# A change to a kernel

A Trainium2 kernel in raw Bass. Each change is traced through the code before it is run; then its result is given, and at the end why.

## The inputs

The reference program's inputs, by name, type and shape:

~~~text
x: float32 [8, 256, 256]
ctx_1024: float32 [8, 77, 256]
L0_attn_mem: float32 [64, 256]
L0_attn_wq: float32 [256, 256]
L0_attn_wk: float32 [256, 256]
L0_attn_wv: float32 [256, 256]
L0_attn_wo: float32 [256, 256]
L0_attn_w1: float32 [1024, 256]
L0_attn_b1: float32 [1024]
L0_attn_w2: float32 [256, 1024]
L0_attn_b2: float32 [256]
L0_attn_lin1: float32 [256, 256]
L0_attn_lin2: float32 [256, 256]
L0_attn_alpha: float32 []
L0_attn_theta: float32 []
L0_xattn_Wq: float32 [256, 256]
L0_xattn_bq: float32 [256]
L0_xattn_Wk: float32 [256, 256]
L0_xattn_bk: float32 [256]
L0_xattn_Wv: float32 [256, 256]
L0_xattn_bv: float32 [256]
L0_xattn_Wo: float32 [256, 256]
L0_xattn_bo: float32 [256]
L0_ffn_router_w: float32 [256, 8]
L0_ffn_router_b: float32 [8]
L0_ffn_routed_w1: float32 [8, 256, 128]
L0_ffn_routed_w3: float32 [8, 256, 128]
L0_ffn_routed_w2: float32 [8, 128, 256]
L0_ffn_shared_w1: float32 [2, 256, 128]
L0_ffn_shared_w3: float32 [2, 256, 128]
L0_ffn_shared_w2: float32 [2, 128, 256]
L1_attn_q_proj: float32 [16, 256, 16]
L1_attn_k_proj: float32 [16, 256, 16]
L1_attn_v_proj: float32 [16, 256, 16]
L1_attn_q_bias: float32 [16, 1, 16]
L1_attn_k_bias: float32 [16, 1, 16]
L1_attn_v_bias: float32 [16, 1, 16]
L1_attn_ln1_g: float32 [256]
L1_attn_ln1_b: float32 [256]
L1_attn_ln2_g: float32 [256]
L1_attn_ln2_b: float32 [256]
L1_attn_ff1_w: float32 [256, 512]
L1_attn_ff1_b: float32 [512]
L1_attn_ff2_w: float32 [512, 256]
L1_attn_ff2_b: float32 [256]
L1_xattn_Wq1: float32 [16, 256, 16]
L1_xattn_bq1: float32 [16, 16]
L1_xattn_Wk1: float32 [16, 256, 16]
L1_xattn_bk1: float32 [16, 16]
L1_xattn_Wv1: float32 [16, 256, 16]
L1_xattn_bv1: float32 [16, 16]
L1_xattn_Wo1: float32 [256, 256]
L1_xattn_bo1: float32 [256]
L1_xattn_Wq2: float32 [16, 256, 16]
L1_xattn_bq2: float32 [16, 16]
L1_xattn_Wk2: float32 [16, 256, 16]
L1_xattn_bk2: float32 [16, 16]
L1_xattn_Wv2: float32 [16, 256, 16]
L1_xattn_bv2: float32 [16, 16]
L1_xattn_Wo2: float32 [256, 256]
L1_xattn_bo2: float32 [256]
L1_ffn_kernel: bfloat16 [256, 256]
L1_ffn_input_scale: float32 [1]
L1_ffn_kernel_scale: float32 [1]
L1_ffn_bias: bfloat16 [256]
L2_attn_w_qkv: float32 [192, 256]
L2_attn_w_out: float32 [256, 64]
L2_xattn_Wq: float32 [256, 256]
L2_xattn_bq: float32 [256]
L2_xattn_Wk: float32 [256, 256]
L2_xattn_bk: float32 [256]
L2_xattn_Wv: float32 [256, 256]
L2_xattn_bv: float32 [256]
L2_xattn_Wo: float32 [256, 256]
L2_xattn_bo: float32 [256]
L2_ffn_gamma_x: float32 [256]
L2_ffn_gamma_slot: float32 [256]
L2_ffn_slot_embeds: float32 [8, 128, 256]
L2_ffn_w1: float32 [256, 1024]
L2_ffn_w2: float32 [1024, 256]
L3_attn_Wa: float32 [256, 256]
L3_attn_ba: float32 [256]
L3_attn_Wb: float32 [256, 256]
L3_attn_bb: float32 [256]
L3_attn_Wc: float32 [256, 256]
L3_attn_bc: float32 [256]
L3_attn_gamma: float32 [256]
L3_attn_beta: float32 [256]
L3_attn_h0: float32 [1, 256]
L3_xattn_fm_w: float32 [16, 16]
L3_xattn_fm_b: float32 [16]
L3_xattn_fc_w: float32 [256, 512]
L3_xattn_fc_b: float32 [256]
L3_ffn_cn_w1: float32 [256, 256]
L3_ffn_cn_b1: float32 [256]
L3_ffn_cn_w2: float32 [256, 128]
L3_ffn_cn_b2: float32 [128]
L3_ffn_cn_w3: float32 [128, 64]
L3_ffn_cn_b3: float32 [64]
L3_ffn_cn_w4: float32 [64, 1]
L3_ffn_cn_b4: float32 [1]
L3_ffn_gc_w1: float32 [256, 128]
L3_ffn_gc_b1: float32 [128]
L3_ffn_gc_w2: float32 [128, 64]
L3_ffn_gc_b2: float32 [64]
L3_ffn_gc_w3: float32 [64, 1]
L3_ffn_gc_b3: float32 [1]
L3_ffn_adaptive_range: float32 [1]
~~~

## The kernel

This version passes the check below. Parts that the changes do not touch are left out, as marked.

~~~python
from contextlib import ExitStack
import concourse.bass as bass
from concourse import mybir
F32 = mybir.dt.float32
BF16 = mybir.dt.bfloat16
U32 = mybir.dt.uint32
I32 = mybir.dt.int32
ALU = mybir.AluOpType
ACT = mybir.ActivationFunctionType
AX = mybir.AxisListType.X
P = 128
B, SEQ, D = 8, 256, 256
# ... lines 13 to 29 left out
PACKS = {
# ... lines 31 to 34 left out
    "L1_attn": [("wq", KC * H * PAD), ("wk", KC * H * PAD), ("wv", KC * H * VW), ("ff1", KC * FF),
# ... lines 36 to 47 left out
ROWS = {
# ... lines 49 to 51 left out
    "L1_attn": [("bv", H * VW), ("ff2b", D)],
# ... lines 53 to 59 left out
SPREAD = {"L1_attn": ["ln1_g", "ln1_b", "ln2_g", "ln2_b"]}
# ... lines 61 to 73 left out
    at, out = 0, {}
# ... lines 75 to 80 left out
class SignalPool:
    def __init__(self, nc, ctx):
        self.nc, self.ctx, self.sems, self.raised, self.own = nc, ctx, {}, {}, {}
    def called(self, stage, name):
        if name in COMMON:
            return name
        own = self.own.setdefault(stage, {})
# ... lines 88 to 94 left out
class Signals:
    def __init__(self, pool, stage, trips, lanes, ahead=(), **per):
        self.stage, self.trips, self.lanes, self.per = stage, trips, lanes, per
        at = {n: pool.called(stage, n) for n in per}
        self.sems = {n: pool.lanes(at[n], lanes) for n in per}
        self.before = [(sem, value) for n in ("done", "zT") if n in pool.sems
                       for sem, value in zip(pool.sems[n], pool.raised[n]) if value]
        self.base = {n: list(pool.raised[at[n]]) for n in per}
        for n, k in per.items():
            for lane in range(lanes):
                pool.raised[at[n]][lane] += trips * k + (n in ahead)
        self.ends = [pool.raised["done"][lane] for lane in (0, 1)]
    def up(self, name, lane=0):
        return self.sems[name][lane], 1
    def at(self, name, lane, trip, n):
        k = self.per[name]
        assert n <= k, (self.stage, name, n, k)
        return self.sems[name][lane], trip * k + (self.base[name][lane] + n)
class Chain:
    def __init__(self, eng, sig, lane, trip):
        self.eng, self.sig, self.lane, self.trip, self.n = eng, sig, lane, trip, 0
# ... lines 116 to 119 left out
    def close(self):
        assert self.n == self.sig.per["dve_step"], (self.sig.stage, self.n)
# ... lines 122 to 126 left out
        self.tensor, self.size, self.at = tensor, size, 0
# ... lines 128 to 142 left out
def enter(k, eng, sig):
    for sem, value in sig.before:
        eng.wait_ge(sem, value)
    sem, value = k.loaded[sig.stage]
# ... lines 147 to 150 left out
def x_of(k, trip, lane, lanes=2):
# ... lines 152 to 156 left out
def w_of(k, stage, name, rows=None):
    at, n = k.pack[stage][name]
    ap = k.slot[stage][:, at:at + n]
    return ap if rows is None else ap.rearrange("p (r n) -> p r n", r=rows)
def row_of(k, stage, name):
    at, n = k.rows[stage][name]
    return k.rowslot[stage][0:1, at:at + n]
def spread_of(k, stage, name):
    at, n = k.spread[stage][name]
    return k.slot[stage][:, at:at + n]
def col_of(k, name, c=0, parts=P):
    at, _ = k.colpos[name]
# ... lines 169 to 173 left out
    at, n = k.maskpos[name]
# ... lines 175 to 179 left out
    link(dve.tensor_scalar(y.bitcast(I32), v.bitcast(I32), -0.5, RSQRT_GUESS, ALU.mult, ALU.add))
    for _ in range(3):
        link(dve.scalar_tensor_tensor(t, y, -0.5, y, ALU.mult, ALU.mult))
        link(dve.tensor_tensor(t, t, v, ALU.mult))
        link(dve.scalar_tensor_tensor(y, t, 1.5, y, ALU.add, ALU.mult))
def layernorm(k, ch, src, dst, st):
    v = k.nc.vector
    for t in (0, 1):
        ins = v.bn_stats(st[:, 6 * t:6 * t + 6], src[:, t, :])
    ch.link(ins)
    hold(k, ch.eng, "vector")
    for t in (0, 1):
        ins = v.bn_aggr(st[:, 12 + 2 * t:14 + 2 * t], st[:, 6 * t:6 * t + 6])
    ch.link(ins)
    ch.link(v.tensor_scalar(st[:, 16:18], st[:, 13:16:2], LN_EPS, None, ALU.add))
    rsqrt(k, ch.link, st[:, 18:20], st[:, 16:18], st[:, 20:22])
    for t in (0, 1):
        ins = v.tensor_scalar(dst[:, t, :], src[:, t, :], st[:, 12 + 2 * t:13 + 2 * t], st[:, 18 + t:19 + t],
# ... lines 198 to 204 stand in the diff
    dve.wait_ge(*sig.at("done", lane, trip, 0))
    hold(k, dve, "vector")
    for t in (0, 1):
        k.nc.vector.bn_stats(k.stats[:, bass.ds((tile + t) * 6, 6)], k.xs[:, bass.ds(tile + t, 1), :].squeeze(1))
def norms_vector(k, dve, s):
    v = k.nc.vector
    ch = Chain(dve, s.sig, 0, 0)
    hold(k, dve, "vector")
    of = lambda t: k.stats[:, 6 * (SPARE + t):6 * (SPARE + t + 1)]
    for t in range(TILES - s.fresh, TILES):
        ins = v.bn_stats(of(t), k.xs[:, SPARE + t, :])
    ch.link(ins)
    hold(k, dve, "vector")
    for t in range(TILES):
        ins = v.bn_aggr(k.norm[:, t, :], of(t))
    ch.link(ins)
    ch.link(v.tensor_scalar(k.var, k.norm[:, 0:TILES, 1:2].rearrange("p t o -> p (t o)"), LN_EPS, None, ALU.add))
    rsqrt(k, ch.link, k.rstd[:, 0:TILES], k.var, k.newton)
# ... lines 223 to 227 left out
        ins = k.nc.vector.tensor_scalar(dst[:, t, :], x[:, t, :], norm[:, t, 0:1], rstd[:, t:t + 1], ALU.subtract,
                                        ALU.mult)
# ... lines 230 to 237 left out
    for lane, buf in enumerate(bufs):
        next_z_vector(k, sig, lane, 0, buf)
def later_z_vector(k, dve, sig, bufs, trip):
    for lane, buf in enumerate(bufs):
# ... lines 242 to 253 left out
        ins = k.nc.tensor.matmul(out, lhsT, rhs, start=start and i == 0, stop=i == n - 1)
    if row is not None:
        ins = k.nc.tensor.matmul(out, k.ones[0:1, 0:out.shape[0]], row, start=False, stop=True)
# ... lines 257 to 263 left out
def attention(kind, p="", width=HD, scale=0.25, topk=False):
    return Bag(p=p, rounds=SELF if kind == "self" else CROSS, causal=kind == "self", width=width,
               ones=width < PAD, vw=width + (width < PAD), nk=P if kind == "self" else CTX, scale=scale, topk=topk)
def attention_signals(a):
    n = len(a.rounds)
    per = {"s_ps": 2 * n, "s_sb": 2 * n, "prob": 2 * n}
    if a.topk:
# ... lines 271 to 273 left out
def attention_buffers(c, a, buf):
    nkb = 2 if a.causal else 1
    buf.qT = c.take(HC, SEQ)
    buf.kT = c.take(HC, 4 * (SEQ if a.causal else CTX))
    buf.v = c.take(nkb, H * a.vw)
    buf.s = c.take(4, 512)
    buf.probT = c.take(4, 512)
    buf.raw = c.take(HC, P)
    buf.o = c.take(2, H * a.width)
    if a.width == HD:
        buf.oT = buf.raw.rearrange("p c q -> p (c q)").rearrange("p (c q) -> p c q", c=H * HD // P)
    else:
        buf.oT = c.take(H * a.width // P, SEQ)
    buf.m, buf.rec, buf.sums = c.take(H), c.take(H), c.take(H)
    if a.topk:
        buf.left = c.take(4, 512)
        buf.top = c.take(H, 4 * 8)
# ... lines 291 to 293 left out
def scores_tensor(k, pe, sig, lane, trip, a, buf, r, banks_):
# ... lines 295 to 301 left out
    for b in banks_:
# ... lines 303 to 307 left out
        keys = cut(buf.kT[:, c, :], head=4)[:, h0:h0 + n, 0:nkb * a.nk]
# ... lines 309 to 312 left out
        ins = k.nc.tensor.matmul(out, buf.qT[:, c, t * P:(t + 1) * P], keys, start=not a.causal, stop=True,
# ... lines 314 to 320 left out
def max_vector(k, dve, sig, lane, trip, ch, a, buf, r, half, lo):
    v = k.nc.vector
    s_ps, s_sb, at = half_views(k, lane, a, buf, r, lo)
    dve.wait_ge(*sig.at("left" if a.topk else a.p + "s_ps", lane, trip, 2 * r + half + 1))
    if not a.topk:
# ... lines 326 to 343 left out
    s_ps, s_sb, at = half_views(k, lane, a, buf, r, lo)
# ... lines 345 to 357 left out
    s_ps, s_sb, at = half_views(k, lane, a, buf, r, lo)
# ... lines 359 to 363 left out
        ins = k.nc.scalar.activation(s_sb[:, h, :], s_ps[:, h, :], ACT.Exp, scale=a.scale, bias=m)
# ... lines 365 to 368 left out
    k.nc.scalar.activation(s_sb, s_sb, ACT.Exp, scale=a.scale).then_inc(*sig.up(a.p + "prob", lane))
# ... lines 370 to 374 left out
def probs_tensor(k, pe, sig, lane, trip, a, buf, r):
    t, chunks, nkb = a.rounds[r]
    pe.wait_ge(*(sig.at(a.p + "kept", lane, trip, r + 1) if a.topk else sig.at(a.p + "prob", lane, trip, 2 * r + 2)))
# ... lines 378 to 382 left out
def probsT_scalar(k, act, sig, lane, trip, a, buf, r):
# ... lines 384 to 388 left out
    if a.topk:
# ... lines 390 to 419 left out
    at, n = chunks[0], len(chunks)
# ... lines 421 to 424 left out
    pe.wait_ge(*sig.at(a.p + "raw", lane, trip, r + 1))
    for c in a.rounds[r][1]:
        ins = k.nc.tensor.transpose(bank(k, lane, 1)[:, c * P:(c + 1) * P], buf.raw[:, c, :], k.ident[:, :])
    ins.then_inc(*sig.up(a.p + "back_ps", lane))
def outputs_vector(k, dve, sig, lane, trip, ch, a, buf, r):
    v = k.nc.vector
    t, chunks, nkb = a.rounds[r]
    at, n = 4 * chunks[0], 4 * len(chunks)
    e = a.width
    rec = buf.rec[:, 0:n]
    dve.wait_ge(*sig.at(a.p + "back_ps", lane, trip, r + 1))
    view = bank(k, lane, 1).rearrange("p (h e) -> p h e", h=H)[:, at:at + n, :]
    sums = view[:, :, e:e + 1] if a.ones else buf.sums[:, 0:n].unsqueeze(2)
    ch.link(v.reciprocal(rec.unsqueeze(2), sums))
    v.tensor_tensor(buf.o[:, t, at * e:(at + n) * e].rearrange("p (h e) -> p h e", h=n), view[:, :, 0:e],
                    rec.unsqueeze(2).broadcast_to([P, n, e]), ALU.mult).then_inc(*sig.up(a.p + "o", lane))
def attention_units(a):
    n = len(a.rounds)
# ... lines 443 to 451 stand in the diff
            scores_tensor(k, pe, sig, lane, trip, a, buf, r, (2, 3)).then_inc(*sig.up(a.p + "s_ps", lane))
        if before is not None:
            back_tensor(k, pe, sig, lane, trip, a, buf, before)
        if r is not None:
            scores_tensor(k, pe, sig, lane, trip, a, buf, r, (0,))
        if turned is not None:
# ... lines 458 to 464 stand in the diff
        if a.topk and r is not None:
            left_scalar(k, act, sig, lane, trip, a, bufs[lane], r, *HALVES[0])
            shifted_probs_scalar(k, act, sig, lane, trip, a, bufs[lane], r, *HALVES[0])
        elif r is not None:
            probs_scalar(k, act, sig, lane, trip, a, bufs[lane], r, *HALVES[0])
        if turned is not None:
# ... lines 471 to 486 stand in the diff
            shift_vector(k, dve, sig, lane, trip, a, buf, r, *HALVES[0])
        if turned is not None and not a.topk:
            probsT_vector(k, dve, sig, other, trip, a, bufs[other], turned)
        if r is not None:
            max_vector(k, dve, sig, lane, trip, ch, a, buf, r, *HALVES[1])
            if not a.topk:
                shift_vector(k, dve, sig, lane, trip, a, buf, r, *HALVES[1])
def oT_tensor(k, pe, sig, lane, trip, a, buf):
    pe.wait_ge(*sig.at(a.p + "o", lane, trip, len(a.rounds)))
    for c in range(H * a.width // P):
        for t in (0, 1):
            at = (2 * c + t) * P
            ins = k.nc.tensor.transpose(bank(k, lane, 2 + at // 512)[:, at % 512:at % 512 + P],
                                        buf.o[:, t, c * P:(c + 1) * P], k.ident[:, :])
    ins.then_inc(*sig.up(a.p + "oT_ps", lane))
def oT_scalar(k, act, sig, lane, trip, a, buf):
    n = H * a.width // 256
    act.wait_ge(*sig.at(a.p + "oT_ps", lane, trip, 1))
    k.nc.scalar.activation(buf.oT.rearrange("p c t -> p (c t)"), banks(k, lane, 2, n).rearrange("p b f -> p (b f)"),
                           ACT.Copy).then_inc(*sig.up(a.p + "oT", lane))
def out_tensor(k, pe, sig, lane, trip, a, buf, w, row, kc=KC):
    pe.wait_ge(*sig.at(a.p + "oT", lane, trip, 1))
    for t in (0, 1):
        ins = proj_token(k, bank(k, lane, 0)[:, t * D:(t + 1) * D], buf.oT, t * P, w, row, kc)
    ins.then_inc(*sig.up("out_ps", lane))
def residual_vector(k, dve, sig, lane, trip, i=0):
# ... lines 513 to 517 left out
def zT_tensor(k, pe, sig, trip, bufs, at=1):
    for lane, buf in enumerate(bufs):
        pe.wait_ge(*sig.at("z", lane, trip, 1))
        transpose_z_tensor(k, pe, sig, lane, trip, buf.z, bank(k, lane, at)).then_inc(*sig.up("zT_ps", lane))
def zT_scalar(k, act, sig, trip, bufs, at=1):
    for lane, buf in enumerate(bufs):
# ... lines 524 to 528 left out
    bufs = []
    for _ in range(lanes):
        bufs.append(Bag(z=c.take(2, D), zT=c.take(KC, SEQ), st=c.take(22)))
    return c, bufs
def cross_qkv_tensor(k, pe, sig, lane, trip, a, buf, stage, n=""):
    pe.wait_ge(*sig.at("zT" + n.replace("1", ""), lane, trip, 1))
    pe.wait_ge(*sig.at("ctx", lane, trip, 1))
    if n != "2":
        pe.wait_ge(*sig.at("done", lane, trip, 0))
    wq, wk, wv = (w_of(k, stage, w + n, KC) for w in ("wq", "wk", "wv"))
    for c in range(HC):
        proj_feature(k, bank(k, lane, c // 2)[:, c % 2 * SEQ:(c % 2 + 1) * SEQ], wq, buf.zT, c * P, P)
    for c in range(HC):
        proj_feature(k, bank(k, lane, 2)[:, c * P:c * P + CTX], wk, buf.ctxT, c * P, P)
    products(k, bank(k, lane, 3)[0:CTX, 0:H * VW], [(buf.ctxT[:, c, :], wv[:, c, :]) for c in range(KC)],
             row_of(k, stage, "bv" + n)).then_inc(*sig.up(a.p + "qkv_ps", lane))
def q_scalar(k, act, sig, lane, trip, a, buf, bq):
    act.wait_ge(*sig.at(a.p + "qkv_ps", lane, trip, 1))
    for c in range(HC):
        ins = k.nc.scalar.activation(buf.qT[:, c, :], bank(k, lane, c // 2)[:, c % 2 * SEQ:(c % 2 + 1) * SEQ],
                                     ACT.Identity, bias=col_of(k, bq, c))
    ins.then_inc(*sig.up(a.p + "q", lane))
def cross_kv_vector(k, dve, sig, lane, trip, a, buf, bk):
    v = k.nc.vector
    dve.wait_ge(*sig.at(a.p + "qkv_ps", lane, trip, 1))
    at, _ = k.colpos[bk]
    for i in range(4):
        rows = slice(PAD * i, PAD * (i + 1))
# ... lines 557 to 565 stand in the diff
    k.nc.gpsimd.tensor_copy(buf.ctxT, k.ctxT[:, :, bass.ts(trip * 2 + lane, CTX)]).then_inc(*sig.up("ctx", lane))
def xattn_plan(k, stage, topk):
    a = attention("cross", topk=topk)
    c, bufs = lane_buffers(k)
    for buf in bufs:
        buf.ctxT = c.take(KC, CTX)
        attention_buffers(c, a, buf)
    more = {"kept": 2} if topk else {}
    norms = norms_plan(k, stage)
    sig = Signals(k.signals, stage, B // 2, 2, AHEAD, z=1, zT_ps=1, zT=1, ctx=1, qkv_ps=1, q=1, kv=1, oT_ps=1, oT=1,
                  out_ps=1, done=1, dve_step=k.steps[stage], **attention_signals(a), **more)
    return Bag(norms=norms, a=a, bufs=bufs, sig=sig, stage=stage)
def xattn_tensor(k, pe, s):
# ... lines 579 to 587 stand in the diff
        for lane, buf in enumerate(s.bufs):
            out_tensor(k, pe, s.sig, lane, trip, s.a, buf, w_of(k, s.stage, "wo", KC), row_of(k, s.stage, "bo"))
def xattn_scalar(k, act, s):
# ... lines 591 to 614 stand in the diff
        for ch in chains:
            ch.close()
def xattn_gpsimd(k, pool, s):
    enter(k, pool, s.sig)
    with pool.Fori(0, s.sig.trips) as trip:
        for lane, buf in enumerate(s.bufs):
            context_gpsimd(k, pool, s.sig, lane, trip, buf)
def memory_plan(k):
    c = Carve(k.arena, k.arena_size)
    buf = Bag(zT_all=c.take(KC, B * SEQ + MEM), z_all=c.take((TILES + 1) * D), swa_all=c.take((TILES + 1) * D),
              kT_mem=c.take(KC, MEM), v_mem=c.take(SH * SVW), dw1=c.take(KC, HID), dw2=c.take(HID // P, D),
              db1=c.take(HID // P), db2=c.take(D), keep=c.take(1))
    start = c.at
    def window_buffers():
        s = c.take(4, SEQ)
        return Bag(z=c.take(2, D), zT=c.take(KC, SEQ), qT=c.take(KC, SEQ), kT=c.take(KC, SEQ), v=c.take(2, SH * SVW),
                   s=s, probT=c.take(2, 512), o=s[:, 0, :], oT=s[:, 1, :].rearrange("p (c q) -> p c q", c=KC),
                   m=c.take(8))
    def gradient_buffers():
# ... lines 634 to 641 left out
        c.at = start
# ... lines 643 to 659 left out
    sig = lambda trips, lanes, **per: Signals(k.signals, "L0_attn", trips, lanes, **per)
    norms = norms_plan(k, "L0_attn")
    return Bag(
        buf=buf, norms=norms, first=sig(1, 2, done=1),
# ... lines 664 to 669 left out
class WindowTile:
    def __init__(self, k, shared, buf, t):
        self.t = t
        if t == "mem":
            self.rows, self.mask, self.q = MEM, "swam", slice(0, MEM)
            self.keys = [(shared.kT_mem, slice(0, MEM), MEM, shared.v_mem)]
        elif t == 0:
            self.rows, self.mask, self.q = P, "swa0", slice(0, P)
            self.keys = [(shared.kT_mem, slice(0, MEM), MEM, shared.v_mem), (buf.kT, slice(0, P), P, buf.v[:, 0, :])]
        else:
            self.rows, self.mask, self.q = P, "swa1", slice(P, SEQ)
            self.keys = [(buf.kT, slice(0, P), P, buf.v[:, 0, :]), (buf.kT, slice(P, SEQ), P, buf.v[:, 1, :])]
        self.nk = sum(n for _, _, n, _ in self.keys)
# ... lines 683 to 702 left out
        ins = products(k, bank(k, lane, 3 - 3 * t)[0:min(n, P), 0:SH * SVW],
                       [(zT[:, c, t * P:t * P + min(n, P)], wv[:, c, :]) for c in range(KC)],
                       row_of(k, "L0_attn", "v1"))
    ins.then_inc(*sig.up("qkv_ps", lane))
def window_scores_tensor(k, pe, sig, lane, buf, trip, r, w):
# ... lines 708 to 717 left out
    for c in (0, 1):
        for i in (0, 1):
            at = c * SEQ
            half = slice(SD_ * i, SD_ * (i + 1))
            for kT, cols, nk, _ in w.keys:
                ins = mm(bank(k, lane, 1 + i)[0:w.rows, at:at + nk], buf.qT[half, c, w.q], kT[half, c, cols],
# ... lines 724 to 726 left out
def window_probs_tensor(k, pe, sig, lane, buf, trip, r, w):
    pe.wait_ge(*sig.at("prob", lane, trip, r + 1))
    hold(k, pe, "tensor")
    for c in (0, 1):
        for i in (0, 1):
            at = 0
            for kb, (_, _, nk, _) in enumerate(w.keys):
# ... lines 734 to 738 left out
def window_outputs_tensor(k, pe, sig, lane, buf, trip, r, w):
    pe.wait_ge(*sig.at("probT_a", lane, trip, r + 1))
    for c in (0, 1):
        for i in (0, 1):
            h = 2 * c + i
            for kb, (_, _, nk, v) in enumerate(w.keys):
                s = 2 * c + kb
                ins = k.nc.tensor.matmul(bank(k, lane, 1)[0:w.rows, h * SVW:(h + 1) * SVW],
                                         buf.probT[0:nk, i, s * P:s * P + w.rows], v[0:nk, h * SVW:(h + 1) * SVW],
                                         start=kb == 0, stop=kb == len(w.keys) - 1)
# ... lines 749 to 752 left out
        ins = k.nc.tensor.transpose(bank(k, lane, 2)[:, c * P:c * P + w.rows], buf.o[0:w.rows, c * P:(c + 1) * P],
                                    k.ident[0:w.rows, 0:w.rows])
# ... lines 755 to 762 left out
def window_tensor(k, pe, sig, shared, bufs, trip, mem=False):
# ... lines 764 to 766 left out
        for lane, buf in lanes:
            window_zT_tensor(k, pe, sig, lane, buf, trip)
    for lane, buf in lanes:
# ... lines 770 to 775 left out
def window_scalar(k, act, sig, shared, bufs, trip, mem=False):
# ... lines 777 to 780 left out
        for lane, buf in lanes:
            act.wait_ge(*sig.at("zT_ps", lane, trip, 1))
            a(buf.zT.rearrange("p c t -> p (c t)"), bank(k, lane, 0), ACT.Copy).then_inc(*sig.up("zT", lane))
    for lane, buf in lanes:
# ... lines 785 to 788 left out
    for r in range(len(tiles[0])):
        for lane, buf in lanes:
# ... lines 791 to 793 left out
        for lane, buf in lanes:
            w = tiles[lane][r]
            act.wait_ge(*sig.at("probT_ps", lane, trip, r + 1))
            for kb, (_, _, nk, _) in enumerate(w.keys):
# ... lines 798 to 800 left out
        for lane, buf in lanes:
# ... lines 802 to 805 left out
def window_vector(k, dve, sig, shared, bufs, trip, mem=False):
# ... lines 807 to 809 left out
    chains = [Chain(dve, sig, lane, trip) for lane, _ in lanes]
    n, rows = (MEM, MEM) if mem else (SEQ, P)
    if not mem:
        for lane, buf in lanes:
            ln_vector(k, dve, sig, lane, trip, buf)
    for lane, buf in lanes:
        dve.wait_ge(*sig.at("qkv_ps", lane, trip, 1))
        kT, vv = (shared.kT_mem, shared.v_mem.unsqueeze(1)) if mem else (buf.kT, buf.v)
        v.tensor_copy(kT[:, :, 0:n], bank(k, lane, 2).rearrange("p (c q) -> p c q", c=KC)[:, :, 0:n])
# ... lines 819 to 822 left out
        for lane, buf in lanes:
# ... lines 824 to 830 left out
        for lane, buf in lanes:
# ... lines 832 to 838 left out
        for lane, buf in lanes:
# ... lines 840 to 848 left out
    for lane, buf in lanes:
# ... lines 850 to 855 left out
    for lane, buf in enumerate(bufs):
        pool.wait_ge(*sig.at("zT", lane, trip, 1))
        hold(k, pool, "gpsimd")
        at = trip * 2 + lane
# ... lines 860 to 864 left out
        ins = products(k, bank(k, lane, i)[0:rows, :],
                       [(g.zT[:, c, 0:rows], w_of(k, "L0_attn", "w1T", KC)[:, c, i * 512:(i + 1) * 512])
                        for c in range(KC)], row_of(k, "L0_attn", "b1")[:, i * 512:(i + 1) * 512])
# ... lines 868 to 871 left out
        ins = k.nc.tensor.transpose(bank(k, lane, 2 + c // 4)[:, c % 4 * P:c % 4 * P + rows],
                                    g.a[0:rows, c * P:(c + 1) * P], k.ident[0:rows, 0:rows])
# ... lines 874 to 882 left out
        ins = k.nc.tensor.transpose(bank(k, lane, 1)[:, c * P:c * P + rows], g.e[0:rows, c * P:(c + 1) * P],
                                    k.ident[0:rows, 0:rows])
# ... lines 885 to 888 left out
        ins = products(k, bank(k, lane, 2 + i)[0:rows, :],
                       [(g.eT[:, c, 0:rows], w_of(k, "L0_attn", "w2", KC)[:, c, i * 512:(i + 1) * 512])
                        for c in range(KC)])
# ... lines 892 to 895 left out
        ins = k.nc.tensor.matmul(bank(k, lane, c // 2)[:, c % 2 * D:(c % 2 + 1) * D], g.a[0:rows, c * P:(c + 1) * P],
                                 g.e[0:rows, :])
# ... lines 898 to 914 left out
        for lane, g in enumerate(grads):
# ... lines 916 to 919 left out
    for lane, g in lanes:
# ... lines 921 to 923 left out
    for lane, g in lanes:
# ... lines 925 to 927 left out
    for lane, g in lanes:
# ... lines 929 to 931 left out
def grad_vector(k, dve, sig, shared, grads, trip, rows, mem=False):
    v = k.nc.vector
    lanes = list(enumerate(grads))
    chains = [Chain(dve, sig, lane, trip) for lane, _ in lanes]
# ... lines 936 to 941 left out
    for lane, g in lanes:
# ... lines 943 to 945 left out
    for lane, g in lanes:
# ... lines 947 to 951 left out
    for lane, g in lanes:
# ... lines 953 to 961 left out
    for lane, g in lanes:
# ... lines 963 to 965 left out
    for lane, g in lanes:
# ... lines 967 to 969 left out
    for lane, g in lanes:
# ... lines 971 to 973 left out
    for lane, g in lanes:
# ... lines 975 to 979 left out
def grad_gpsimd(k, pool, sig, shared, grads, trip, rows, mem=False):
    copy = k.nc.gpsimd.tensor_copy
    for lane, g in enumerate(grads):
# ... lines 983 to 996 left out
    at, n = k.colpos["L0_attn_b1"]
# ... lines 998 to 1002 left out
        ins = v.tensor_scalar(grad, grad, theta[0:parts], None, ALU.mult)
# ... lines 1004 to 1006 left out
        ins = v.scalar_tensor_tensor(grad, p, keep[0:parts], grad, ALU.mult, ALU.subtract)
# ... lines 1008 to 1019 left out
        ins = proj_token(k, bank(k, lane, 1)[:, t * D:(t + 1) * D], m.aT, t * P, shared.dw2, shared.db2[0:1, :],
                         HID // P)
# ... lines 1022 to 1030 left out
        ins = proj_token(k, bank(k, lane, 3)[:, t * D:(t + 1) * D], m.omT, t * P, w_of(k, "L0_attn", "lin2", KC))
# ... lines 1032 to 1120 left out
def L0_attn_vector(k, dve, s, x_loaded, const_loaded, n_const):
# ... lines 1122 to 1128 left out
    norms_vector(k, dve, s.norms)
# ... lines 1130 to 1157 left out
def experts_plan(k):
# ... lines 1159 to 1163 left out
    norms = norms_plan(k, "L0_ffn")
    sig = Signals(k.signals, "L0_ffn", B // 2, 2, z=1, zT_ps=1, zT=1, router_ps=1, logit=1, gate=1, h_ps=E_ALL,
                  th=E_ALL, aT=E_ALL, out_ps=E_ROUTED + 1, added=E_ROUTED, done=1, dve_step=k.steps["L0_ffn"])
    return Bag(bufs=bufs, norms=norms, sig=sig)
# ... lines 1168 to 1270 left out
def L0_ffn_vector(k, dve, s):
    enter(k, dve, s.sig)
    norms_vector(k, dve, s.norms)
# ... lines 1274 to 1297 left out
def self_qk_tensor(k, pe, sig, lane, trip, a, buf, stage, left, n=""):
    pe.wait_ge(*sig.at("zT", lane, trip, 1))
    pe.wait_ge(*sig.at(left, lane, trip, 0))
    for i, w in enumerate((w_of(k, stage, "wq" + n, KC), w_of(k, stage, "wk" + n, KC))):
# ... lines 1302 to 1305 left out
def self_v_tensor(k, pe, sig, lane, trip, a, buf, stage, n=""):
    pe.wait_ge(*sig.at(a.p + "q", lane, trip, 1))
    for t in (0, 1):
        ins = proj_token(k, bank(k, lane, t)[:, 0:H * VW], buf.zT, t * P, w_of(k, stage, "wv" + n, KC),
                         row_of(k, stage, "bv" + n))
    ins.then_inc(*sig.up(a.p + "v_ps", lane))
def self_kv_vector(k, dve, sig, lane, trip, a, buf, bk):
# ... lines 1313 to 1315 left out
    for i in range(4):
        rows = slice(PAD * i, PAD * (i + 1))
        src = banks(k, lane, 2, 2)[rows].rearrange("p b f -> p (b f)").rearrange("p (c f) -> p c f", c=HC)
        v.tensor_tensor(buf.kT[rows, :, i * SEQ:(i + 1) * SEQ], src,
# ... lines 1320 to 1322 left out
def block_plan(k):
# ... lines 1324 to 1329 left out
    norms = norms_plan(k, "L1_attn")
    sig = Signals(k.signals, "L1_attn", B // 2, 2, AHEAD, z=1, zT_ps=1, zT=1, qkv_ps=1, q=1, v_ps=1, kv=1, x1=1, x1T_ps=1,
                  x1T=1, f_ps=1, f=1, out_ps=1, taken=1, done=1, dve_step=k.steps["L1_attn"], **attention_signals(a))
    return Bag(norms=norms, a=a, bufs=bufs, sig=sig)
def L1_attn_tensor(k, pe, s):
    sig, st = s.sig, "L1_attn"
    enter(k, pe, sig)
    zT_tensor(k, pe, sig, 0, s.bufs, 2)
    with pe.Fori(0, sig.trips) as trip:
# ... lines 1339 to 1342 left out
        attention_tensor(k, pe, sig, trip, s.a, s.bufs)
# ... lines 1344 to 1359 left out
def L1_attn_scalar(k, act, s):
# ... lines 1361 to 1363 left out
    with act.Fori(0, sig.trips) as trip:
        for lane, buf in enumerate(s.bufs):
            q_scalar(k, act, sig, lane, trip, s.a, buf, "L1_attn_bq")
        attention_scalar(k, act, sig, trip, s.a, s.bufs)
        for lane, buf in enumerate(s.bufs):
            act.wait_ge(*sig.at("x1T_ps", lane, trip, 1))
            k.nc.scalar.activation(buf.x1T.rearrange("p c t -> p (c t)"), bank(k, lane, 2), ACT.Copy)\
                .then_inc(*sig.up("x1T", lane))
        for lane, buf in enumerate(s.bufs):
            act.wait_ge(*sig.at("f_ps", lane, trip, 1))
            for c in range(FF // P):
                ins = k.nc.scalar.activation(buf.f[:, c, :],
                                             bank(k, lane, c // 2)[:, c % 2 * SEQ:(c % 2 + 1) * SEQ], ACT.Relu,
                                             bias=col_of(k, "L1_attn_ff1b", c))
            ins.then_inc(*sig.up("f", lane))
        zT_scalar(k, act, sig, trip + 1, s.bufs, 2)
def gained_ln_vector(k, ch, src, dst, st, gain, shift):
    v = k.nc.vector
    ch.link(layernorm(k, ch, src, dst, st))
    ch.link(v.tensor_tensor(dst, dst, gain.unsqueeze(1).broadcast_to([P, 2, D]), ALU.mult))
    return v.tensor_tensor(dst, dst, shift.unsqueeze(1).broadcast_to([P, 2, D]), ALU.add)
def L1_attn_vector(k, dve, s):
    v, sig = k.nc.vector, s.sig
# ... lines 1387 to 1394 stand in the diff
            stats_vector(k, dve, sig, lane, trip)
        for lane, buf in enumerate(s.bufs):
            self_kv_vector(k, dve, sig, lane, trip, s.a, buf, "L1_attn_bk")
        attention_vector(k, dve, sig, trip, chains, s.a, s.bufs)
        for lane, buf in enumerate(s.bufs):
            ch = chains[lane]
            dve.wait_ge(*sig.at("o", lane, trip, len(s.a.rounds)))
            ch.link(v.tensor_tensor(buf.z, buf.z, buf.o, ALU.add))
            gained_ln_vector(k, ch, buf.z, buf.x1, buf.st, g1, b1).then_inc(*sig.up("x1", lane))
        later_z_vector(k, dve, sig, s.bufs, trip)
        for lane, buf in enumerate(s.bufs):
            ch = chains[lane]
            y = buf.o
            dve.wait_ge(*sig.at("out_ps", lane, trip, 1))
            ch.link(v.tensor_tensor(buf.x1, buf.x1, bank(k, lane, 3).rearrange("p (t d) -> p t d", t=2), ALU.add))
            dve.sem_inc(*sig.up("taken", lane))
            ch.link(gained_ln_vector(k, ch, buf.x1, y, buf.st, g2, b2))
            x = x_of(k, trip, lane)
            v.tensor_tensor(x, x, y, ALU.add).then_inc(*sig.up("done", lane))
            ch.close()
def two_attentions_plan(k):
    a, b = attention("self"), attention("cross", p="c_")
    c, bufs = lane_buffers(k)
    for buf in bufs:
        attention_buffers(c, a, buf)
        buf.second = Bag(zT=buf.zT, ctxT=c.take(KC, CTX), qT=buf.qT, kT=c.take(HC, 4 * CTX), v=buf.v, s=buf.s,
                                     probT=buf.probT, raw=buf.raw, o=buf.o, oT=buf.oT, m=buf.m,
                         rec=buf.rec, sums=buf.sums)
        buf.ctxT = buf.second.ctxT
    norms = norms_plan(k, "L1_xattn")
    sig = Signals(k.signals, "L1_xattn", B // 2, 2, AHEAD, z=1, zT_ps=1, zT=1, ctx=1, qkv_ps=1, q=1, v_ps=1, kv=1, oT_ps=1,
                  oT=1, hT_ps=1, zT2=1, c_qkv_ps=1, c_q=1, c_kv=1, c_oT_ps=1, c_oT=1, out_ps=1, done=1,
                  dve_step=k.steps["L1_xattn"], **attention_signals(a), **attention_signals(b))
    return Bag(norms=norms, a=a, b=b, bufs=bufs, seconds=[buf.second for buf in bufs], sig=sig)
def L1_xattn_tensor(k, pe, s):
# ... lines 1430 to 1432 left out
    with pe.Fori(0, sig.trips) as trip:
# ... lines 1434 to 1437 left out
        attention_tensor(k, pe, sig, trip, s.a, s.bufs)
# ... lines 1439 to 1446 left out
        for lane, buf in enumerate(s.seconds):
            cross_qkv_tensor(k, pe, sig, lane, trip, s.b, buf, st, "2")
        attention_tensor(k, pe, sig, trip, s.b, s.seconds)
        for lane, buf in enumerate(s.seconds):
            oT_tensor(k, pe, sig, lane, trip, s.b, buf)
        zT_tensor(k, pe, sig, trip + 1, s.bufs)
        for lane, buf in enumerate(s.seconds):
            out_tensor(k, pe, sig, lane, trip, s.b, buf, w_of(k, st, "wo2", KC), row_of(k, st, "bo2"))
def L1_xattn_scalar(k, act, s):
# ... lines 1456 to 1458 left out
    with act.Fori(0, sig.trips) as trip:
        for lane, buf in enumerate(s.bufs):
            q_scalar(k, act, sig, lane, trip, s.a, buf, "L1_xattn_bq1")
        attention_scalar(k, act, sig, trip, s.a, s.bufs)
        for lane, buf in enumerate(s.bufs):
            oT_scalar(k, act, sig, lane, trip, s.a, buf)
        for lane, buf in enumerate(s.bufs):
            act.wait_ge(*sig.at("hT_ps", lane, trip, 1))
            for c in range(KC):
                ins = k.nc.scalar.activation(buf.zT[:, c, :], bank(k, lane, 0)[:, c * SEQ:(c + 1) * SEQ],
                                             ACT.Identity, bias=col_of(k, "L1_xattn_bo1", c))
            ins.then_inc(*sig.up("zT2", lane))
        for lane, buf in enumerate(s.seconds):
            q_scalar(k, act, sig, lane, trip, s.b, buf, "L1_xattn_bq2")
        attention_scalar(k, act, sig, trip, s.b, s.seconds)
        for lane, buf in enumerate(s.seconds):
            oT_scalar(k, act, sig, lane, trip, s.b, buf)
        zT_scalar(k, act, sig, trip + 1, s.bufs)
def L1_xattn_vector(k, dve, s):
# ... lines 1478 to 1485 stand in the diff
            stats_vector(k, dve, sig, lane, trip)
        for lane, buf in enumerate(s.bufs):
            self_kv_vector(k, dve, sig, lane, trip, s.a, buf, "L1_xattn_bk1")
        attention_vector(k, dve, sig, trip, chains, s.a, s.bufs)
        for lane, buf in enumerate(s.seconds):
            cross_kv_vector(k, dve, sig, lane, trip, s.b, buf, "L1_xattn_bk2")
        attention_vector(k, dve, sig, trip, chains, s.b, s.seconds)
        later_z_vector(k, dve, sig, s.bufs, trip)
        for lane, buf in enumerate(s.bufs):
            residual_vector(k, dve, sig, lane, trip)
            chains[lane].close()
def round_e4m3(k, link, u, power, near, out):
    v = k.nc.vector
    link(v.tensor_scalar(power.bitcast(U32), u.bitcast(U32), 0x7F800000, None, ALU.bitwise_and))
    link(v.tensor_scalar(power, power, 2.0 ** -6, 1.5 * 2.0 ** 20, ALU.max, ALU.mult))
    link(v.tensor_tensor(near, u, power, ALU.add))
    link(v.tensor_tensor(near, near, power, ALU.subtract))
    link(v.tensor_tensor(power, near, near, ALU.mult))
# ... lines 1504 to 1529 left out
def fp8_plan(k):
# ... lines 1531 to 1537 left out
    norms = norms_plan(k, "L1_ffn")
    prep = Signals(k.signals, "L1_ffn", 1, 1, dve_step=k.steps["fp8_prep"], done=1)
    sig = Signals(k.signals, "L1_ffn", B // 2, 2, z=1, zT_ps=1, zT=1, q=1, out_ps=1, done=1,
                  dve_step=k.steps["L1_ffn"])
    return Bag(norms=norms, bufs=bufs, w=w, prep=prep, sig=sig)
# ... lines 1543 to 1559 left out
def L1_ffn_vector(k, dve, s):
    v, sig, w = k.nc.vector, s.sig, s.w
    enter(k, dve, s.prep)
    norms_vector(k, dve, s.norms)
# ... lines 1564 to 1595 left out
def width_one_plan(k):
# ... lines 1597 to 1606 left out
    norms = norms_plan(k, "L2_attn")
    prep = Signals(k.signals, "L2_attn", 1, 2, done=1)
    sig = Signals(k.signals, "L2_attn", B // 2, 2, z=1, zT_ps=1, zT=1, qkv_ps=1, kv=1, parts=1, s_ps=GROUPS,
                  prob=GROUPS, pv_ps=GROUPS, raw=GROUPS // 2, oT=1, out_ps=1, done=1, dve_step=k.steps["L2_attn"])
    moved = Signals(k.signals, "L2_attn", B // 2, 2, rows=ROWS_DMAS * 16, heads=2 * 4 * 16)
    return Bag(norms=norms, bufs=bufs, prob=prob, prep=prep, sig=sig, moved=moved)
# ... lines 1613 to 1720 left out
def L2_attn_vector(k, dve, s):
    v, sig = k.nc.vector, s.sig
    enter(k, dve, s.prep)
    norms_vector(k, dve, s.norms)
# ... lines 1725 to 1770 left out
def slots_plan(k):
# ... lines 1772 to 1781 left out
    norms = norms_plan(k, "L2_ffn")
    prep = Signals(k.signals, "L2_ffn", 1, 1, se=1, seT_ps=1, seT=1, done=1, dve_step=k.steps["slots_prep"])
    sig = Signals(k.signals, "L2_ffn", B, 1, z=1, zT_ps=1, zT=1, lT_ps=1, ex=1, l=1, l_ps=1, cmax=1, comb=1,
                  disp=1, dispT_ps=1, dispT_a=1, dispT_v=1, slots_ps=1, slots=1, combT_ps=1, combT_a=1, combT_v=1,
                  hid_ps=16, hid=16, proc_ps=2, proc=2, out_ps=1, done=1, dve_step=k.steps["L2_ffn"])
    return Bag(norms=norms, buf=buf, prep=prep, sig=sig)
# ... lines 1788 to 2020 left out
def L2_ffn_vector(k, dve, s):
# ... lines 2022 to 2024 left out
    norms_vector(k, dve, s.norms)
# ... lines 2026 to 2034 left out
def scan_plan(k):
# ... lines 2036 to 2041 left out
    norms = norms_plan(k, "L3_attn")
    prep = Signals(k.signals, "L3_attn", 1, 1, done=1)
    sig = Signals(k.signals, "L3_attn", B // 2, 2, z=1, zT_ps=1, zT=1, abc_ps=1, abc=1, o=1, out_ps=1, done=1,
                  dve_step=k.steps["L3_attn"])
    return Bag(norms=norms, bufs=bufs, ones=ones, prep=prep, sig=sig)
# ... lines 2047 to 2085 left out
def L3_attn_vector(k, dve, s):
    v, sig = k.nc.vector, s.sig
    enter(k, dve, s.prep)
    norms_vector(k, dve, s.norms)
# ... lines 2090 to 2127 left out
def features_plan(k):
# ... lines 2129 to 2133 left out
    norms = norms_plan(k, "L3_xattn")
    sig = Signals(k.signals, "L3_xattn", B // 2, 2, AHEAD, z=1, zT_ps=1, zT=1, ctx=1, qkv_ps=1, q=1, kv=1, oT_ps=1, oT=1,
                  out_ps=1, done=1, dve_step=k.steps["L3_xattn"], **attention_signals(a))
    return Bag(norms=norms, a=a, bufs=bufs, sig=sig)
def L3_xattn_tensor(k, pe, s):
# ... lines 2139 to 2142 left out
    with pe.Fori(0, sig.trips) as trip:
        for lane, buf in enumerate(s.bufs):
            pe.wait_ge(*sig.at("zT", lane, trip, 1))
            pe.wait_ge(*sig.at("ctx", lane, trip, 1))
            pe.wait_ge(*sig.at("done", lane, trip, 0))
            for src, n, at in ((buf.zT, SEQ, 0), (buf.ctxT, CTX, 2)):
                for c in range(HC):
                    out = bank(k, lane, c // 2)[:, c % 2 * SEQ:(c % 2 + 1) * SEQ] if at == 0 else \
                        bank(k, lane, 2)[:, c * P:c * P + CTX]
                    for d in range(KC):
                        k.nc.tensor.matmul(out, wf[:, d, c * P:(c + 1) * P], src[:, d, :], start=d == 0, stop=False)
                    k.nc.tensor.matmul(out, bf[:, c * P:(c + 1) * P], k.ones[0:1, 0:n], start=False, stop=True)
            products(k, bank(k, lane, 3)[0:CTX, 0:D], [(buf.ctxT[:, c, :], wv[:, c, :]) for c in range(KC)],
                     row_of(k, st, "bv")).then_inc(*sig.up("qkv_ps", lane))
        attention_tensor(k, pe, sig, trip, s.a, s.bufs)
        for lane, buf in enumerate(s.bufs):
            oT_tensor(k, pe, sig, lane, trip, s.a, buf)
        zT_tensor(k, pe, sig, trip + 1, s.bufs)
        for lane, buf in enumerate(s.bufs):
            out_tensor(k, pe, sig, lane, trip, s.a, buf, w_of(k, st, "fc", 4), row_of(k, st, "fcb"), 4)
def L3_xattn_scalar(k, act, s):
    sig, a = s.sig, k.nc.scalar.activation
    enter(k, act, sig)
    zT_scalar(k, act, sig, 0, s.bufs)
    with act.Fori(0, sig.trips) as trip:
        for lane, buf in enumerate(s.bufs):
            act.wait_ge(*sig.at("qkv_ps", lane, trip, 1))
            a(buf.qT.rearrange("p c t -> p (c t)"), banks(k, lane, 0, 2).rearrange("p b f -> p (b f)"), ACT.Exp,
              scale=col_of(k, "sign"))
            for i in range(4):
                rows = slice(PAD * i, PAD * (i + 1))
                a(buf.kT[rows, :, i * CTX:(i + 1) * CTX], cut(bank(k, lane, 2)[rows], chunk=HC)[:, :, 0:CTX],
                  ACT.Exp, scale=col_of(k, "sign")[rows])
            v = buf.v[0:CTX, 0, :].rearrange("p (h e) -> p h e", h=H)
            v_ps = bank(k, lane, 3)[0:CTX, 0:D].rearrange("p (h e) -> p h e", h=H)
            a(v[:, :, 0:HD], v_ps, ACT.Exp)
            a(v[:, :, HD:2 * HD], v_ps, ACT.Exp, scale=-1.0).then_inc(*sig.up("q", lane))
        attention_scalar(k, act, sig, trip, s.a, s.bufs)
        for lane, buf in enumerate(s.bufs):
            oT_scalar(k, act, sig, lane, trip, s.a, buf)
        zT_scalar(k, act, sig, trip + 1, s.bufs)
def L3_xattn_vector(k, dve, s):
# ... lines 2185 to 2192 stand in the diff
            stats_vector(k, dve, sig, lane, trip)
        attention_vector(k, dve, sig, trip, chains, s.a, s.bufs)
        later_z_vector(k, dve, sig, s.bufs, trip)
        for lane, buf in enumerate(s.bufs):
            residual_vector(k, dve, sig, lane, trip)
            chains[lane].close()
CYCLES = 3
GN = 4
def coupling_plan(k):
    c, bufs = lane_buffers(k)
    for buf in bufs:
        buf.o = [buf.z, c.take(2, D)]
        buf.gT, buf.g1, buf.g2, buf.g2b, buf.gf = c.take(KC), c.take(1), c.take(1), c.take(P), c.take(1)
        buf.h1, buf.h2, buf.h3, buf.tf = c.take(KC, SEQ), c.take(SEQ), c.take(SEQ), c.take(2)
        buf.c0, buf.cp, buf.cn = c.take(2), c.take(2), c.take(2)
    w = Bag(half_b=c.take(2), ar=c.take(3), zeros=c.take(P))
    norms = norms_plan(k, "L3_ffn")
    prep = Signals(k.signals, "L3_ffn", 1, 1, done=1)
    sig = Signals(k.signals, "L3_ffn", B // 2, 2, z=1, g_ps=GN, gT=GN, oT_ps=CYCLES, oT=CYCLES,
                  hid_ps=3 * CYCLES, hid=3 * CYCLES, tf_ps=CYCLES, tf=CYCLES, turn=CYCLES, done=1, stored=16,
                  dve_step=k.steps["L3_ffn"])
    return Bag(norms=norms, bufs=bufs, w=w, prep=prep, sig=sig)
# ... lines 2215 to 2302 left out
def L3_ffn_vector(k, dve, s):
    v, sig, w = k.nc.vector, s.sig, s.w
    enter(k, dve, s.prep)
    norms_vector(k, dve, s.norms)
# ... lines 2307 to 2346 left out
STEPS = dict(window_mem=2, window=4, grad_mem=4, grad=3, update=2, memory=2, L0_xattn=34, L0_ffn=20, L1_attn=42,
             L1_xattn=15, fp8_prep=26, L1_ffn=11, L2_attn=9, L2_xattn=6, slots_prep=13, L2_ffn=16, L3_attn=21, L3_xattn=6,
             L3_ffn=7)
def build(nc, a):
    ctx = ExitStack()
    with ctx:
# ... lines 2353 to 2391 left out
        k.signals = SignalPool(nc, ctx)
        k.signals.lanes("done", 2)
# ... lines 2394 to 2408 left out
        s["L1_attn"] = block_plan(k)
# ... lines 2410 to 2467 left out
        def _(pe):
# ... lines 2469 to 2472 left out
            L1_attn_tensor(k, pe, s["L1_attn"])
# ... lines 2474 to 2482 left out
        def _(act):
# ... lines 2484 to 2487 left out
            L1_attn_scalar(k, act, s["L1_attn"])
# ... lines 2489 to 2497 left out
        def _(dve):
# ... lines 2499 to 2501 left out
            L1_attn_vector(k, dve, s["L1_attn"])
# ... lines 2503 to 2511 left out
def layouts(i):
# ... lines 2513 to 2518 left out
    def padded(w):
        out = np.zeros((w.shape[0], H, PAD), f32)
        out[:, :, 0:HD] = w.reshape(w.shape[0], H, HD)
        return out.reshape(w.shape[0], H * PAD)
    def widened(w, heads, e):
        out = np.zeros((w.shape[0], heads, e + 1), f32)
# ... lines 2525 to 2530 left out
    def low(w):
        out = np.zeros((P, w.shape[1]), f32)
# ... lines 2533 to 2552 left out
    put_rows(st, v1=with_ones(np.zeros(D, f32), SH, SD_), b1=g(st, "b1"), b2=g(st, "b2"))
# ... lines 2554 to 2561 left out
    st = "L1_attn"
# ... lines 2563 to 2582 left out
    wf, wv = np.zeros((H, HD, H, 2, HD), f32), np.zeros((H, HD, H, HD), f32)
# ... lines 2584 to 2641 left out
~~~

## The check

Each version is built for the chip and then run in the instruction-level simulator with its race detector on. The run must end, and the outputs must be finite and agree with the reference within bounds. A version can fail by a data race, a semaphore race, a deadlock, NaN or inf, wrong values, a read of memory that it has not written, or a refusal by the build. The simulator fills memory that was never written with NaN and refuses most reads of bytes that still belong to an earlier tile.

## Change 1, to the kernel above

~~~diff
--- before.py
+++ after.py
@@ -198,7 +198,9 @@
                               ALU.subtract, ALU.mult)
     return ins
 def norms_plan(k, stage):
+    narrow_heads = "xattn" in stage or stage == "L1_attn"
     return Bag(sig=Signals(k.signals, stage, 1, 1, dve_step=3 + RSQRT_STEPS),
+               keys=Signals(k.signals, stage, 1, 1, zeros=1) if narrow_heads else None,
                fresh=TILES if stage == "L0_attn" else 2 if stage == "L3_attn" else 4)
 def stats_vector(k, dve, sig, lane, trip, lanes=2):
     tile = trip * (2 * lanes) + (2 * lane + SPARE - 2 * lanes)
@@ -443,9 +445,11 @@
     real = lambda r: r if 0 <= r < n else None
     return [(lane, real(r), real(r - 1), 1 - lane, real(r if lane else r - 1)) for r in range(n + 1) for lane in (0, 1)]
 HALVES = ((0, 2), (1, 0))
-def attention_tensor(k, pe, sig, trip, a, bufs):
+def attention_tensor(k, pe, sig, trip, a, bufs, after_first=None):
     for lane, r, before, other, turned in attention_units(a):
         buf = bufs[lane]
+        if after_first and (lane, r) == (1, 0):
+            after_first()
         if before is not None:
             outputs_tensor(k, pe, sig, lane, trip, a, buf, before)
         if r is not None:
@@ -458,7 +462,7 @@
             probs_tensor(k, pe, sig, other, trip, a, bufs[other], turned)
         if r is not None:
             scores_tensor(k, pe, sig, lane, trip, a, buf, r, (1,)).then_inc(*sig.up(a.p + "s_ps", lane))
-def attention_scalar(k, act, sig, trip, a, bufs):
+def attention_scalar(k, act, sig, trip, a, bufs, after_first=None):
     for lane, r, before, other, turned in attention_units(a):
         if before is not None:
             raw_scalar(k, act, sig, lane, trip, a, bufs[lane], before)
@@ -471,16 +475,20 @@
             probsT_scalar(k, act, sig, other, trip, a, bufs[other], turned)
         if a.topk and r is not None:
             left_scalar(k, act, sig, lane, trip, a, bufs[lane], r, *HALVES[1])
+            if after_first and (lane, r) == (0, 0):
+                after_first()
             shifted_probs_scalar(k, act, sig, lane, trip, a, bufs[lane], r, *HALVES[1])
         elif r is not None:
             probs_scalar(k, act, sig, lane, trip, a, bufs[lane], r, *HALVES[1])
-def attention_vector(k, dve, sig, trip, chains, a, bufs):
+def attention_vector(k, dve, sig, trip, chains, a, bufs, after_first=None):
     for lane, r, before, other, turned in attention_units(a):
         ch, buf = chains[lane], bufs[lane]
         if a.topk and turned is not None:
             topk_vector(k, dve, sig, other, trip, a, bufs[other], turned)
         if r is not None:
             max_vector(k, dve, sig, lane, trip, ch, a, buf, r, *HALVES[0])
+        if after_first and (lane, r) == (0, 0):
+            after_first()
         if before is not None:
             outputs_vector(k, dve, sig, lane, trip, ch, a, buf, before)
         if r is not None and not a.topk:
@@ -557,9 +565,11 @@
         v.tensor_tensor(buf.kT[rows, :, i * CTX:(i + 1) * CTX], cut(bank(k, lane, 2)[rows], chunk=HC)[:, :, 0:CTX],
                         k.cols[rows, at:at + HC].unsqueeze(2).broadcast_to([PAD, HC, CTX]), ALU.add)
     v.tensor_copy(buf.v[0:CTX, 0, :], bank(k, lane, 3)[0:CTX, 0:H * VW]).then_inc(*sig.up(a.p + "kv", lane))
-def keys_vector(k, bufs):
+def keys_vector(k, dve, sig, bufs):
     for buf in bufs:
-        k.nc.vector.memset(buf.kT, 0.0)
+        ins = k.nc.vector.memset(buf.kT, 0.0)
+    ins.then_inc(*sig.up("zeros"))
+    dve.wait_ge(*sig.at("zeros", 0, 0, 1))
 def context_gpsimd(k, pool, sig, lane, trip, buf):
     pool.wait_ge(*sig.at("done", lane, trip, 0))
     hold(k, pool, "gpsimd")
@@ -579,9 +589,11 @@
     enter(k, pe, s.sig)
     zT_tensor(k, pe, s.sig, 0, s.bufs)
     with pe.Fori(0, s.sig.trips) as trip:
-        for lane, buf in enumerate(s.bufs):
-            cross_qkv_tensor(k, pe, s.sig, lane, trip, s.a, buf, s.stage)
-        attention_tensor(k, pe, s.sig, trip, s.a, s.bufs)
+        cross_qkv_tensor(k, pe, s.sig, 0, trip, s.a, s.bufs[0], s.stage)
+        second = lambda: cross_qkv_tensor(k, pe, s.sig, 1, trip, s.a, s.bufs[1], s.stage)
+        if not s.a.topk:
+            second()
+        attention_tensor(k, pe, s.sig, trip, s.a, s.bufs, second if s.a.topk else None)
         for lane, buf in enumerate(s.bufs):
             oT_tensor(k, pe, s.sig, lane, trip, s.a, buf)
         zT_tensor(k, pe, s.sig, trip + 1, s.bufs)
@@ -591,24 +603,28 @@
     enter(k, act, s.sig)
     zT_scalar(k, act, s.sig, 0, s.bufs)
     with act.Fori(0, s.sig.trips) as trip:
-        for lane, buf in enumerate(s.bufs):
-            q_scalar(k, act, s.sig, lane, trip, s.a, buf, s.stage + "_bq")
-        attention_scalar(k, act, s.sig, trip, s.a, s.bufs)
+        q_scalar(k, act, s.sig, 0, trip, s.a, s.bufs[0], s.stage + "_bq")
+        second = lambda: q_scalar(k, act, s.sig, 1, trip, s.a, s.bufs[1], s.stage + "_bq")
+        if not s.a.topk:
+            second()
+        attention_scalar(k, act, s.sig, trip, s.a, s.bufs, second if s.a.topk else None)
         for lane, buf in enumerate(s.bufs):
             oT_scalar(k, act, s.sig, lane, trip, s.a, buf)
         zT_scalar(k, act, s.sig, trip + 1, s.bufs)
 def xattn_vector(k, dve, s):
     enter(k, dve, s.sig)
     norms_vector(k, dve, s.norms)
-    keys_vector(k, s.bufs)
     first_z_vector(k, s.sig, s.bufs)
+    keys_vector(k, dve, s.norms.keys, s.bufs)
     with dve.Fori(0, s.sig.trips) as trip:
         chains = [Chain(dve, s.sig, lane, trip) for lane in (0, 1)]
         for lane in (0, 1):
             stats_vector(k, dve, s.sig, lane, trip)
-        for lane, buf in enumerate(s.bufs):
-            cross_kv_vector(k, dve, s.sig, lane, trip, s.a, buf, s.stage + "_bk")
-        attention_vector(k, dve, s.sig, trip, chains, s.a, s.bufs)
+        cross_kv_vector(k, dve, s.sig, 0, trip, s.a, s.bufs[0], s.stage + "_bk")
+        second = lambda: cross_kv_vector(k, dve, s.sig, 1, trip, s.a, s.bufs[1], s.stage + "_bk")
+        if not s.a.topk:
+            second()
+        attention_vector(k, dve, s.sig, trip, chains, s.a, s.bufs, second if s.a.topk else None)
         later_z_vector(k, dve, s.sig, s.bufs, trip)
         for lane, buf in enumerate(s.bufs):
             residual_vector(k, dve, s.sig, lane, trip)
@@ -1387,8 +1403,8 @@
     g1, b1, g2, b2 = (spread_of(k, "L1_attn", n) for n in SPREAD["L1_attn"])
     enter(k, dve, sig)
     norms_vector(k, dve, s.norms)
-    keys_vector(k, s.bufs)
     first_z_vector(k, sig, s.bufs)
+    keys_vector(k, dve, s.norms.keys, s.bufs)
     with dve.Fori(0, sig.trips) as trip:
         chains = [Chain(dve, sig, lane, trip) for lane in (0, 1)]
         for lane in (0, 1):
@@ -1478,8 +1494,8 @@
     sig = s.sig
     enter(k, dve, sig)
     norms_vector(k, dve, s.norms)
-    keys_vector(k, s.bufs + s.seconds)
     first_z_vector(k, sig, s.bufs)
+    keys_vector(k, dve, s.norms.keys, s.bufs + s.seconds)
     with dve.Fori(0, sig.trips) as trip:
         chains = [Chain(dve, sig, lane, trip) for lane in (0, 1)]
         for lane in (0, 1):
@@ -2185,8 +2201,8 @@
     sig = s.sig
     enter(k, dve, sig)
     norms_vector(k, dve, s.norms)
-    keys_vector(k, s.bufs)
     first_z_vector(k, sig, s.bufs)
+    keys_vector(k, dve, s.norms.keys, s.bufs)
     with dve.Fori(0, sig.trips) as trip:
         chains = [Chain(dve, sig, lane, trip) for lane in (0, 1)]
         for lane in (0, 1):
~~~

### Trace

1. Hunks in order.
- `norms_plan`: adds `keys=Signals(..., zeros=1)` for every stage whose name contains "xattn", and for `L1_attn`. This is a new one-lane signal.
- `attention_tensor`, `attention_scalar`, `attention_vector`: an optional `after_first` callback, at (1,0), at (0,0) inside the `topk` branch, and at (0,0) respectively.
- `keys_vector`: takes `dve, sig`. The last memset increments `zeros`, then the vector queue waits for it.
- `xattn_tensor`, `xattn_scalar`, `xattn_vector`: lane 1's projection is postponed into the attention for `topk` only. In `xattn_vector`, `keys_vector` also moves from before to after `first_z_vector`.
- `L1_attn_vector`, `L1_xattn_vector`, `L3_xattn_vector`: the same move. The buffers are `kT` of each lane, and also of `seconds` in `L1_xattn`.

2. Does each caller of `keys_vector` get a semaphore rather than `None`? The callers are `xattn_vector` (stage names ending in xattn, as `STEPS` lists `L0_xattn` and `L2_xattn`), `L1_attn`, `L1_xattn` and `L3_xattn`. The expression `"xattn" in stage or stage == "L1_attn"` covers all of them, and each plan keeps `norms=norms`. No `None` is dereferenced.

3. Are the counts of `zeros` right? `Signals(..., 1, 1, zeros=1)` has trips 1, lanes 1, k=1. `at("zeros", 0, 0, 1)` gives 0*1 + (base + 1). One increment is made: `ins` is the last memset of the loop, and `ins.then_inc` stands outside the `for`. `raised` rises by 1, which agrees. Both increment and wait are on the vector queue, in that order, so no hang arises. With four buffers in `L1_xattn`, only the fourth memset signals. ScalarE and VectorE queues are strict FIFO by the Trainium skill (PSUM page), and the earlier memsets precede it there.

4. Can `zeros` share a physical semaphore with another name? `called` keeps `own` per stage, and lines 88 to 94 are left out. The visible part shows `base` being taken from `raised`, so reuse across stages is counted. `enter` makes each engine wait on `before` (the `done` and `zT` totals) ahead of the new increment. Nothing printed shows a collision.

5. `topk` reordering, PE: unit (0,0) issues lane 0's scores on banks (2,3), (0,), (1,). Then at (1,0) `second()` issues lane 1's `cross_qkv_tensor`, which waits for `zT`, `ctx` and `done` of lane 1; none of those depends on attention in the same trip. Scores of lane 1 follow.

ScalarE: `left` half 0, shifted probs half 0, `left` half 1, then `q_scalar` for lane 1, waiting for lane 1's `qkv_ps`, which PE reaches after only lane 0's scores. VectorE: max half 0, then lane 1's `cross_kv_vector` on the same `qkv_ps`, then max half 1. ScalarE's shifted probs half 1 may wait for VectorE's max half 1, which waits for `left` half 1, already issued before `q_scalar`. There is no cycle: PE's lane 0 scores need only `q`/`kv` of lane 0, issued first on both engines. On a middle trip and on trip 3 the same order holds, with the bases raised by trip*k. Lane 1's projection banks are lane 1's own, and `done` of the previous trip still gates them.

6. For the non-`topk` path, `second()` is called at once after lane 0 and the argument is `None`, so the instruction order is the earlier one on all three engines. `L1_attn`, `L1_xattn` and `L3_xattn` call attention without the new argument. That part is inert.

7. The moved memset: who else writes `kT`, and what ordered them? In the `xattn` stages, `cross_kv_vector` writes `buf.kT` on VectorE. It follows the memset on the same queue, with the `zeros` wait between. In `L1_attn` and `L1_xattn`, `self_kv_vector` writes `buf.kT` on VectorE, and the second `kT` goes through `cross_kv_vector`. PE reads `kT` only for scores, after those writes. These stages are ordered, and better than by queue order alone.

8. `L3_xattn` differs. `L3_xattn_scalar` writes the keys on ScalarE: `a(buf.kT[rows, :, i * CTX:(i + 1) * CTX], ..., ACT.Exp, ...)`, after `act.wait_ge(*sig.at("qkv_ps", lane, trip, 1))` only. `L3_xattn_vector` runs `keys_vector(k, dve, s.norms.keys, s.bufs)` on those same `kT` buffers. What orders VectorE's memset ahead of ScalarE's Exp?

Before the change the memset preceded `first_z_vector`, so the path was: memset, z increment on VectorE, PE's `zT_tensor` wait for `z`, `zT_ps`, ScalarE's `zT`, PE's `qkv_ps`, ScalarE's write. The z increment stood behind the memset on an in-order queue.

Now z is raised by `first_z_vector` before either memset is issued. Following trip 0, lane 0 backwards from `qkv_ps`: PE waits for `zT` (from `z`, before the memsets), `ctx` (GpSimd, which waits for `done` at count 0, met from the previous stage) and `done` at 0. None of these comes after the memset.

9. Does the new `zeros` signal close it? Its only printed wait is `dve.wait_ge(...)` in `keys_vector`; neither ScalarE nor PE waits on it. `stats_vector` comes after it on VectorE but signals neither ScalarE nor PE. The next VectorE signals to either come from `attention_vector`, whose `max_vector` waits for `s_ps`, which PE raises only after reading `kT`. So they come later than the Exp write and cannot order it.

10. Is the overlap real in bytes? The memset covers all of `buf.kT`; the Exp writes rows PAD*i to PAD*(i+1) in columns i*CTX to (i+1)*CTX of the same tensor. It is a write against a write by two engines. On a late memset the exponentials would become zeros, and PE's score reads of `kT` would race with it too. Lane 1's memset is the later of the two, though lane 1's `qkv_ps` comes later as well. By time the memset probably lands first, so the values may well come out right, but the accesses remain unordered. Lines 295 to 301 might hold a wait in `scores_tensor`; that would concern PE's read and come after the ScalarE write, so it cannot close this.

11. Weighing. The `topk` interleaving and the counts hold. The one fault met is in `L3_xattn`: moving the memset behind the z increment removed its only path to ScalarE, and `zeros` is waited on by VectorE alone. It is unordered on every schedule, so the forecast is that the race detector reports a data race on `kT` between VectorE's memset and ScalarE's Exp, ahead of any wrong value.

Verdict before the run: it fails with a data race (chance of passing: 6 in 100).

### Result

The version failed with a data race.

~~~text
RaceCondition: Single-core race (core 0)
WRITE(arena) without proper synchronization with prior op WRITE(arena) which is DVE instruction #5540, but this WRITE is only synchronized with DVE instructions through #5539.
Prior Instruction I-12424 : DVE Memset out=[dt.float32@arena_set+3270:[[27300, 128], [1, 1232]]] mode=Const constant=0 
Current Instruction I-6586 : ACT Activation out=[dt.float32@arena_set+3270:[[27300, 32], [308, 4], [1, 77]]] in=[dt.float32@ps_set+1024:[[4096, 32], [128, 4], [1, 77]], 0, dt.float32@cols_set+76:[[79, 32], [1, 1]], 0] func=ActivationFunctionType.Exp 
~~~

## Trying a fix

Steps 8 to 10 found it: DVE #5540 is the `kT` memset (1232 columns), and ACT's I-6586 is the `L3_xattn_scalar` Exp into rows 0 to 31, ordered only through #5539. ScalarE needs its own wait on `zeros`, which leaves `first_z_vector` ahead of the memsets.

~~~diff
--- before.py
+++ after.py
@@ -2181,4 +2181,5 @@
     enter(k, act, sig)
     zT_scalar(k, act, sig, 0, s.bufs)
+    act.wait_ge(*s.norms.keys.at("zeros", 0, 0, 1))
     with act.Fori(0, sig.trips) as trip:
         for lane, buf in enumerate(s.bufs):
~~~

The last memset raises `zeros`, so the ScalarE wait covers both lanes before any Exp, and PE's reads follow ScalarE's signal. VectorE reaches the memsets without waiting for ScalarE's loop, so no cycle forms. The count stays base plus 1. A later stage's reuse of the semaphore should follow `done`, which depends on ScalarE. The left-out semaphore mapping and `scores_tensor` waits leave a small risk. Chance of passing: 92 in 100.

The patched version passed the check.

The pass confirms that one ScalarE wait orders the `kT` writes, in the simulator only; the patched version was not run on a chip. It cures the fault and keeps every line of the change. It gives up the overlap of lane 0's Exp with lane 1's memset. Swapping the two calls back in `L3_xattn_vector` would also do, at the cost of the early `z`. That PE's reads follow ScalarE's signal is a guess at left-out lines of `scores_tensor`.

## Why change 1 failed

The architecture page of the Trainium skill gives the rule: engines run in parallel and synchronize only through semaphores, so unsynced access to the same memory is a real hazard. Before the change the memsets stood ahead of the `z` increment on VectorE's in-order queue, so the chain from `z` to `qkv_ps` covered them. A chip is exposed too: a late memset would zero finished keys. Timing probably favours the memset, but that is not run.

The trace in hindsight. Step 8 decided it, and step 9 closed the escape through `zeros`; both hold. The result settles the doubt of step 10: no left-out wait orders the two writes. Step 4 rests on the left-out body of `called`, step 5 on the left-out `bank` for its claim that lane 1's banks are its own, and step 7 on left-out waits for PE's reads. The patched version keeps the `topk` interleaving and the counts, so those closings stand in the simulator. The further race of step 10, PE's reads of `kT`, is not named by the message; in the patched version those reads likely follow ScalarE's `q`, behind the new wait.

To carry over. When an initialising write is moved behind a signal that other engines wait on, list every engine that writes or reads that buffer in each stage sharing the helper, and check that each one still has a wait reaching back to the write.
